# A change to a kernel

A Trainium2 kernel in raw Bass. Each change is traced through the code before it is run; then its result is given, and at the end why.

## The inputs

From the reference program:

~~~python
kernel_name = 'mk_xattn_ffn_d1_seqx_r8_200a4c'
~~~

The reference program's inputs, by name, type and shape:

~~~text
x: float32 [4, 256, 128]
ctx_1024: float32 [4, 256, 128]
L0_ffn_gate_w: float32 [128, 8]
L0_ffn_gate_b: float32 [8]
L0_ffn_w1: float32 [8, 128, 512]
L0_ffn_w3: float32 [8, 128, 512]
L0_ffn_w2: float32 [8, 512, 128]
~~~

## The kernel

This version passes the check below. Parts that the changes do not touch are left out, as marked.

~~~python
from contextlib import ExitStack
import numpy as np
import concourse.bass as bass
from concourse import mybir
P = 128
BATCH, SEQ, D = 4, 256, 128
HEADS, HEAD_DIM = 16, 8
EXPERTS, FFN, TOP_K = 8, 512, 2
EPS = 1e-5
TILES = BATCH * SEQ // P
TPB = SEQ // P
GROUPS = HEADS // 4
# ... lines 13 to 20 left out
FT = FFN // P
TOKENS = BATCH * SEQ
SLOTS = P
SLOT_TILES = TOP_K * TOKENS // SLOTS + EXPERTS - 1
SEEN = TOKENS - SEQ
EARLY = -(-(TOP_K * SEEN - EXPERTS * (SLOTS - 1)) // SLOTS)
LATER = SLOT_TILES - EARLY
PAD_TILES = SLOT_TILES - TOP_K * TOKENS // SLOTS
PADS = EXPERTS + PAD_TILES
SLOT_ROWS = EXPERTS * TOKENS + PAD_TILES * SLOTS
WEIGHT_COL, TARGET_COL = D, D + 1
ROW = D + 2
EW = 3 * FFN
ROUNDS = ((0, 4), (4, 6), (6, 8))
NEVER = 3e38
def constants():
    def high(a):
        bits = np.ascontiguousarray(a, np.float32).view(np.uint32).astype(np.uint64)
        return ((bits + 0x800) & 0xFFFFF000).astype(np.uint32).view(np.float32)
    slope = np.cumprod(np.full(HEADS, 2.0 ** (-8.0 / HEADS), np.float32), dtype=np.float32)
    token = np.arange(SEQ, dtype=np.float32).reshape(TPB, P).T[:, :, None]
    q = np.zeros((P, TPB, HEADS, 8), np.float32)
    k = np.zeros((P, TPB, HEADS, 8), np.float32)
    down = (-token * slope).astype(np.float32)
# ... lines 45 to 48 left out
    p = np.arange(P)
    fold = (p[:, None] % VHIGH == np.arange(VHIGH)) & (p[:, None] < VROWS)
    return np.concatenate([np.eye(P), np.where(p[None, :] > p[:, None], -1e30, 0.0),
                           np.where(p[:, None] > p[None, :], -1e30, 0.0),
                           q.reshape(P, -1), k.reshape(P, -1), fold], 1).astype(np.float32)
def routing_constants():
    p = np.arange(P)
    before = (p[:, None] < p[None, :]).astype(np.float32)
    first_slot = np.arange(EXPERTS) * TOKENS + 1
# ... lines 58 to 66 stand in the diff
    unused = unused.astype(np.int32).view(np.float32)
    return np.concatenate([before, np.broadcast_to(shared, (P, shared.size)),
                           targets.reshape(P, -1), unused], 1)
def build(nc, x, ctx_in, gate_w, gate_b, w1, w3, w2, consts, route, out, slots, results):
    F32, F32R, BF16 = mybir.dt.float32, mybir.dt.float32r, mybir.dt.bfloat16
    I32 = mybir.dt.int32
    ALU, ACT, AX = mybir.AluOpType, mybir.ActivationFunctionType, mybir.AxisListType
    ds = bass.ds
    with ExitStack() as stack:
        def sb(name, shape, dt=F32):
            return stack.enter_context(nc.sbuf_tensor(name, shape, dt))
        def sem(name):
            return stack.enter_context(nc.semaphore(name))
# ... lines 80 to 86 left out
        tokens = sb("tokens", [P, 4, TILES * D])
        x_in = tokens[:, 0].rearrange("p (t d) -> p t d", d=D)
        x_norm = tokens[:, 1].rearrange("p (t d) -> p t d", d=D)
        q_nat = tokens[:, 2].rearrange("p (n r) -> p n r", r=ROWS)
        k_nat = tokens[:, 3].rearrange("p (n r) -> p n r", r=ROWS)
        k_in = sb("k_in", [P, TPB, D])
        v_in = sb("v_in", [P, TPB, D])
# ... lines 94 to 100 stand in the diff
        veps = sb("veps", [P, TILES])
        power = sb("power", [P, TILES])
        rstd = sb("rstd", [P, TILES])
# ... lines 104 to 107 left out
        zeros = sb("zeros", [P, TPB * D])
# ... lines 109 to 116 left out
        attn = sb("attn", [P, TPB, HALF, HEAD_DIM])
        x_mid = sb("x_mid", [P, TILES, D])
        pads = sb("pads", [P, PADS, ROW])
# ... lines 120 to 140 stand in the diff
        n_tiles = sb("n_tiles", [P, EXPERTS])
        n_left = sb("n_left", [P, EXPERTS])
        n_up_to = sb("n_up_to", [P, EXPERTS])
# ... lines 144 to 146 left out
        first_row = sb("first_row", [P, LATER])
        passed = sb("passed", [P, LATER, EXPERTS])
        tile_expert = sb("tile_expert", [P, LATER])
        tile_first = sb("tile_first", [P, LATER])
        tile_row = sb("tile_row", [P, SLOT_TILES], I32)
        tile_weights = sb("tile_weights", [P, SLOT_TILES], I32)
        xs = sb("xs", [P, SLOT_TILES, ROW])
        xst = [sb(f"xst{i}", [P, SLOTS]) for i in range(2)]
# ... lines 155 to 157 left out
        y = sb("y", [P, SLOT_TILES, D])
        y_all = sb("y_all", [P, TILES, TOP_K, D])
        y_sum = sb("y_sum", [P, TILES, D])
# ... lines 161 to 165 left out
        g_ps = [banks[:, 0], banks[:, 1]]
        u_ps = [banks[:, 2], banks[:, 3]]
        turned = [banks[:, 4], banks[:, 5]]
# ... lines 169 to 176 stand in the diff
        tile_no = rc[:, at:at + LATER]
        at += LATER
        targets = rc[:, at:at + TILES * TOP_K].rearrange("p (t k) -> p t k", k=TOP_K)
        unused = rc[:, at + TILES * TOP_K:]
        def xs_ps(t):
            if t == 0:
                return banks[:, 1, 0:SLOTS]
            return banks[:, 6, D:D + SLOTS] if t < EARLY else banks[:, 7, 0:SLOTS]
        def round_logits(r):
            lo, hi = ROUNDS[r]
            return misc[:, SEQ:SEQ + (hi - lo) * EXPERTS].rearrange("p (t e) -> p t e", e=EXPERTS)
        def round_ranks(r):
            lo, hi = ROUNDS[r]
            bank = banks[:, 0] if r == 1 else misc
            return bank[:, SEQ:SEQ + (hi - lo + 1) * EXPERTS]\
# ... lines 192 to 204 left out
        w_in = sem("w_in")
        route_in = sem("route_in")
        pads_zeroed = sem("pads_zeroed")
        pads_ready = sem("pads_ready")
        pads_in = sem("pads_in")
# ... lines 210 to 216 stand in the diff
        masks_ready = sem("masks_ready")
        var_ready = sem("var_ready")
        rstd_ready = sem("rstd_ready")
# ... lines 220 to 239 left out
        x_kept = sem("x_kept")
        logits_done = sem("logits_done")
        logits_kept = sem("logits_kept")
        logits_shifted = sem("logits_shifted")
        gate_exp = sem("gate_exp")
        chosen_ready = sem("chosen_ready")
# ... lines 246 to 266 left out
        LAST = BATCH - 1
        @block.sync
        def _(sp):
            tiled = lambda a: a.rearrange("(n p) d -> p n d", p=P)
            sp.dma_start(x_in[:, 0:TPB], tiled(x)[:, 0:TPB]).then_inc(first_in, 16)
            sp.dma_start(k_in[:], tiled(ctx_in)[:, 0:TPB]).then_inc(k_loaded, 16)
            sp.dma_start(v_in[:], tiled(ctx_in)[:, 0:TPB]).then_inc(v_loaded, 16)
            sp.dma_start(x_in[:, TPB:], tiled(x)[:, TPB:]).then_inc(rest_in, 16)
            sp.dma_start(gate_sb[:], gate_w).then_inc(gate_in, 16)
            sp.dma_start(bias_sb[:], gate_b.partition_broadcast(P)).then_inc(gate_in, 16)
            def load_keys(b):
                sp.wait_ge(k_nat_ready, b)
                sp.dma_start(k_in[:], tiled(ctx_in)[:, ds(TPB * b, TPB)]).then_inc(k_loaded, 16)
            def load_values(b):
                sp.wait_ge(v_ready[0], b)
# ... lines 282 to 292 stand in the diff
                                          max_val=SLOT_ROWS - SLOTS)
                    sp.dma_start(xs[:, t, :], slots[ds(first, SLOTS), :]).then_inc(xs_in[t], 16)
            sp.wait_ge(rows_ready, 1)
            sp.wait_ge(slots_out[0], 16 * TOP_K * SEEN // P)
            load_slots(range(EARLY))
            sp.wait_ge(rows_ready, 2)
# ... lines 299 to 312 stand in the diff
                pe.sem_inc(s, 1)
            def stack_group(g, bank):
                for nat, at in ((q_nat, 0), (k_nat, SEQ)):
                    for t in range(TPB):
                        src = nat[:, t * HEADS + 4 * g:t * HEADS + 4 * g + 4, :]
                        last = nc.tensor.transpose(bank[:, at + t * P:at + (t + 1) * P],
                                                   src.rearrange("p h r -> p (h r)"), ident)
                last.then_inc(stacked, 1)
            def masked(banks_, mask):
                for j in range(2):
                    nc.tensor.matmul(diagonal(banks_[:, j]), cb[:, 0, :],
                                     mask.unsqueeze(1).broadcast_to([P, 2, P]),
                                     start=True, stop=False, skip_group_check=True)
            def rows_of(half, j):
                return slice(ROWS * (2 * half + j), ROWS * (2 * half + j + 1))
# ... lines 328 to 349 left out
            def values(g, half):
                sums = pv[0:VROWS, 0:SEQ]
                for j in range(2):
                    h = 4 * g + 2 * half + j
                    first, final = 2 * half + j == 0, 2 * half + j == 3
                    for t, cols, to in ((0, slice(0, SEQ), sums),
                                        (1, slice(SEQ, SEQ + P), sums[:, P:SEQ])):
# ... lines 357 to 376 left out
            def turn_x(r):
                lo, hi = ROUNDS[r]
                for t in range(lo, hi):
                    last = nc.tensor.transpose(misc[:, (t - lo) * P:(t - lo + 1) * P],
                                               xm[:, t, 0, 0:D], ident)
                last.then_inc(x_turned, 1)
            def gate(r):
                lo, hi = ROUNDS[r]
                for t in range(lo, hi):
                    last = nc.tensor.matmul(round_logits(r)[:, t - lo, :],
                                            xt[:, t * P:(t + 1) * P], gate_sb[:],
                                            start=True, stop=True, skip_group_check=True)
                last.then_inc(logits_done, 1)
            def rank(r):
                lo, hi = ROUNDS[r]
                ranks = round_ranks(r)
                nc.tensor.matmul(ranks[:, 0:hi - lo, :].rearrange("p t e -> p (t e)"), before_b[:],
                                 chosen[:, lo:hi].rearrange("p t e -> p (t e)"),
                                 start=True, stop=False, skip_group_check=True)
                for t in range(lo, hi):
                    last = nc.tensor.matmul(
                        ranks[:, t + 1 - lo:, :], ones_b[:],
                        chosen[:, t, :].unsqueeze(1).broadcast_to([P, hi - t, EXPERTS]),
                        start=False, stop=t == hi - 1, skip_group_check=True)
                last.then_inc(ranked, 1)
            zeros_b = zeros[:, 0:P // 2].bitcast(BF16)
            def keep_clock(count):
                for _ in range(count):
                    nc.tensor.matmul(banks[:, 4, SCORE_COLS:], zeros_b, zeros_b,
                                     start=True, stop=True, skip_group_check=True)
            pe.wait_ge(pool_chain, 1)
            keep_clock(48)
# ... lines 409 to 424 left out
            keep_clock(4)
# ... lines 426 to 429 left out
            keep_clock(4)
# ... lines 431 to 433 left out
            keep_clock(2)
# ... lines 435 to 438 left out
            keep_clock(6)
            pe.wait_ge(max_done[0], 3)
            scores_for_exp(0, 1)
            def sequence(b, last_one):
                for g in range(GROUPS):
                    n = 4 * b + g
                    more = [not last_one or g + ahead < GROUPS for ahead in range(4)]
# ... lines 446 to 449 left out
                    if not last_one and g == 1:
                        if b == LAST - 1:
                            pe.wait_ge(x_kept, 1)
                        pe.wait_ge(q_nat_ready, b + 2)
                        pe.wait_ge(k_nat_ready, b + 2)
                        stack_group(0, misc)
# ... lines 456 to 461 stand in the diff
                        scores_for_maxima((g + 3) % GROUPS, 0)
                    pe.wait_ge(pv_kept, after(n))
                    if g == 0:
                        pe.wait_ge(attn_done[1], after(b))
                    if g == 2 and not last_one:
# ... lines 467 to 481 stand in the diff
                        scores_for_maxima((g + 3) % GROUPS, 0)
                    if more[2]:
                        pe.wait_ge(max_split, n + 3)
                        pe.wait_ge(stack_kept, GROUPS * BATCH if last_one else n + 4)
# ... lines 486 to 493 stand in the diff
                        turn_max()
                    if more[1] and more[3]:
# ... lines 496 to 502 left out
                    if not last_one and g:
                        pe.wait_ge(q_max_ready, n + 3)
                        if b == LAST - 1 and g == 1:
                            pe.wait_ge(logits_kept, 1)
                        if b == LAST - 1 and g == 3:
                            pe.wait_ge(ranks_kept, 1)
                        stack_group(g, misc)
# ... lines 510 to 515 stand in the diff
                        turn_x(b - (LAST - 1))
            def turn_slots(t):
                pe.wait_ge(xs_in[t], 16)
# ... lines 519 to 522 left out
                nc.tensor.transpose(xs_ps(t), xs[:, t, 0:D], ident).then_inc(xs_turned, 1)
            def up(t):
# ... lines 525 to 529 left out
                for m, (ps, done) in enumerate(((g_ps[t % 2], gate_up_done), (u_ps[t % 2], up_done))):
                    nc.tensor.matmul(ps, xst[t % 2][:], weights[:, ds(own + m * FFN, FFN)],
                                     start=True, stop=True).then_inc(done, 1)
                return own
            def turn_hidden(t):
# ... lines 535 to 537 left out
                for j in range(FT):
# ... lines 539 to 541 left out
            def down(t, own):
# ... lines 543 to 547 left out
                for j in range(FT):
                    last = nc.tensor.matmul(y_ps, hid_t[t % 2][:, j * P:(j + 1) * P],
                                            weights[:, ds(own + 2 * FFN + j * D, D)],
                                            start=j == 0, stop=j == FT - 1,
                                            skip_group_check=True)
                last.then_inc(down_done, 1)
            for b in range(LAST):
                sequence(b, False)
# ... lines 556 to 561 stand in the diff
            pe.wait_ge(w_in, 16 * (2 + EXPERTS))
            own = {0: up(0)}
            turn_slots(1)
# ... lines 565 to 569 left out
            pe.wait_ge(x_kept, 3)
            gate(2)
            own[2] = up(2)
            pe.wait_ge(chosen_ready, 3)
            pe.wait_ge(logits_kept, 3)
            rank(2)
# ... lines 576 to 585 left out
            keep_clock(20)
# ... lines 587 to 599 left out
        def _(act):
# ... lines 601 to 614 left out
            def exponentials(g, half, n):
# ... lines 616 to 619 left out
                src = s2[half][:, :, 0:SCORE_COLS]
                nc.scalar.activation(probs[half][:], src, ACT.Exp)
                nc.scalar.activation(p_high[g % 2][half][:], src, ACT.Exp)\
# ... lines 623 to 636 stand in the diff
                act.wait_ge(pv_done[1], after(n + 1))
                act.wait_ge(pv_turned[g // 2], after(b))
                nc.scalar.activation(o_t[:, g, :], pv[0:VROWS, 0:SEQ], ACT.Copy)\
                    .then_inc(pv_kept, 1)
            def sequence(b, last_one):
                for g in range(GROUPS):
                    n = 4 * b + g
                    if last_one and g == GROUPS - 1:
                        keep_sums(g, b, n)
                    elif g % 2 and not last_one:
# ... lines 647 to 652 left out
                        exponentials(g + 1, 1, n + 1)
                        keep_sums(g, b, n)
                    if b >= LAST - 1 and g == 0:
# ... lines 656 to 677 stand in the diff
                nc.scalar.activation(xt[:, lo * P:hi * P], misc[:, 0:(hi - lo) * P],
                                     ACT.Copy).then_inc(x_kept, 1)
            def copy_x(b):
                act.wait_ge(x_norm_ready, b + 1)
                ts = slice(TPB * b, TPB * (b + 1))
                nc.scalar.activation(xm[:, ts, 1, 0:D], xm[:, ts, 0, 0:D], ACT.Copy)\
                    .then_inc(x_copied, 1)
# ... lines 685 to 691 stand in the diff
                if t >= 2:
                    act.wait_ge(mul_done, t - 1)
                nc.scalar.activation(silu[t % 2][:], g_ps[t % 2], ACT.Silu).then_inc(silu_done, 1)
# ... lines 695 to 705 left out
            for b in range(LAST):
                sequence(b, False)
            sequence(LAST, True)
# ... lines 709 to 713 left out
            copy_x(LAST)
            keep_slots(2)
            keep_hidden(0)
            gate_exponentials(2)
# ... lines 718 to 733 left out
        def _(pool):
            pool_steps = [0]
            def link(ins):
                pool_steps[0] += 1
                ins.then_inc(pool_chain, 1)
                pool.wait_ge(pool_chain, pool_steps[0])
# ... lines 740 to 742 left out
            def low_keys():
                nc.gpsimd.tensor_tensor(k_rows[:, :, 1, :].bitcast(F32R), k_src,
                                        k_rows[:, :, 0, :], ALU.subtract).then_inc(k_nat_ready, 1)
            def keys(b):
                pool.wait_ge(k_loaded, 16 * b + 16)
                nc.gpsimd.tensor_tensor(k_rows[:, :, 2, :].bitcast(F32R), k_src,
                                        none(TPB * HEADS), ALU.add)
                link(nc.gpsimd.tensor_tensor(k_rows[:, :, 0, :].bitcast(F32R), k_src,
                                             none(TPB * HEADS), ALU.add))
# ... lines 752 to 759 left out
            def value_columns(b, grp):
                pool.wait_ge(v_loaded, 16 * b + 16)
                for low in (False, True):
                    for t in range(TPB):
                        for i, dst in enumerate(parts(t, grp, low)):
                            at = (2 * grp + i) * 4 * HEAD_DIM
                            src = v_in[:, t, at:at + 4 * HEAD_DIM]\
# ... lines 767 to 802 left out
            nc.gpsimd.memset(pads[:], 0.0).then_inc(pads_zeroed, 1)
# ... lines 804 to 831 left out
            pool.wait_ge(pads_in, 16 * (EXPERTS + 1))
# ... lines 833 to 849 left out
        def _(dve):
# ... lines 851 to 853 left out
            def link(ins):
                steps[0] += 1
                ins.then_inc(dve_chain, 1)
                dve.wait_ge(dve_chain, steps[0])
# ... lines 858 to 862 left out
            def moments(tiles, scale):
# ... lines 864 to 866 left out
                at = slice(tiles[0], tiles[-1] + 1)
# ... lines 868 to 884 left out
            def queries(b_next):
# ... lines 886 to 888 left out
                link(nc.vector.tensor_copy(
                    rows[:, :, 0:2, :].bitcast(F32R),
                    src.unsqueeze(2).broadcast_to([P, TPB * HEADS, 2, HEAD_DIM])))
                nc.vector.tensor_tensor(rows[:, :, 2, :].bitcast(F32R), src, rows[:, :, 0, :],
                                        ALU.subtract).then_inc(q_nat_ready, 1)
            def maxima(half, count, s1=s1):
# ... lines 895 to 897 left out
                hs = slice(2 * half, 2 * half + 2)
                nc.vector.tensor_reduce(neg_max[:, 0, hs], s1[:, :, 0:P], AX.X, ALU.max,
                                        negate=True)
                return nc.vector.tensor_reduce(neg_max[:, 1, hs], s1[:, :, P:P + SEQ], AX.X,
                                               ALU.max, negate=True).then_inc(max_done[half], 1)
            def split_maxima(count):
# ... lines 904 to 908 left out
                nc.vector.tensor_tensor(max_nat[:, :, :, MAX_COL + 1].bitcast(F32R), neg_max[:],
                                        max_nat[:, :, :, MAX_COL], ALU.subtract)\
                    .then_inc(max_split, 1)
            def place_maxima(g, count):
                dve.wait_ge(max_turned, count)
                dve.wait_ge(stack_kept, count)
                nc.vector.tensor_tensor(q_max_t[:, g, :], misc[:, 0:SEQ],
                                        qk_t[:, g, 0, :].bitcast(F32), ALU.add)\
                    .then_inc(q_max_ready, 1)
            def finish_heads(b, grp, turned):
                dve.wait_ge(pv_turned[grp], after(b + 1))
                o = turned.rearrange("p t (h c) -> p t h c", c=VCOLS)
                link(nc.vector.reciprocal(r_den[:], o[:, :, :, HEAD_DIM]))
                nc.vector.tensor_tensor(
                    attn[:], o[:, :, :, 0:HEAD_DIM],
                    r_den[:].unsqueeze(3).broadcast_to([P, TPB, HALF, HEAD_DIM]), ALU.mult)\
                    .then_inc(attn_done[grp], 1)
            def add_residual(b, grp):
                dve.wait_ge(attn_done[grp], after(b + 1))
                cols = slice(grp * HALF * HEAD_DIM, (grp + 1) * HALF * HEAD_DIM)
                return nc.vector.tensor_tensor(
                    x_mid[:, ds(TPB * b, TPB), cols], attn[:].rearrange("p t h c -> p t (h c)"),
                    x_in[:, ds(TPB * b, TPB), cols], ALU.add)
            def low_probs(g, n, half=1):
                dve.wait_ge(exp_done[half], after(n + 1))
                nc.vector.tensor_tensor(p_low[g % 2][half][:], probs[half][:],
                                        p_high[g % 2][half][:].bitcast(F32), ALU.subtract)\
# ... lines 936 to 939 left out
            tile_sums(x_in, range(TPB, TILES))
            moments(range(TPB, TILES), float(HEAD_DIM))
# ... lines 942 to 951 left out
            link(x_normalised(range(7, TILES)))
            def x_mid_normalised(b):
                dve.wait_ge(rstd_ready, b + 3)
                for t in range(TPB * b, TPB * (b + 1)):
                    last = nc.vector.tensor_scalar(xm[:, t, 0, 0:D], x_mid[:, t, :],
                                                   stats[:, 2 * t:2 * t + 1], rstd[:, t:t + 1],
                                                   ALU.subtract, ALU.mult)
                last.then_inc(x_norm_ready, 1)
            def routing_constants_in():
                dve.wait_ge(route_in, 16)
# ... lines 962 to 967 stand in the diff
                nc.vector.tensor_copy(pads[:, :, TARGET_COL].bitcast(I32), unused.bitcast(I32))\
                    .then_inc(pads_ready, 1)
            def wide(r):
                lo, hi = ROUNDS[r]
                return slice(lo, hi), [P, hi - lo, EXPERTS]
            def keep_logits(r):
                ts, shape = wide(r)
                dve.wait_ge(logits_done, r + 1)
                nc.vector.tensor_tensor(logits[:, ts], round_logits(r),
                                        bias_sb[:].unsqueeze(1).broadcast_to(shape), ALU.add)\
                    .then_inc(logits_kept, 1)
            def choose(r):
                ts, shape = wide(r)
                lo, hi = ROUNDS[r]
                dve.wait_ge(logits_kept, r + 1)
# ... lines 983 to 992 stand in the diff
                                                   -NEVER)
# ... lines 994 to 1019 stand in the diff
                lo, hi = ROUNDS[r]
                before = first_slot if r == 0 else place[:, r - 1, ROUNDS[r - 1][1] - ROUNDS[r - 1][0]]
                dve.wait_ge(ranked, r + 1)
                nc.vector.tensor_tensor(place[:, r, 0:hi - lo + 1], round_ranks(r),
# ... lines 1024 to 1036 stand in the diff
                shape = [P, count, EXPERTS]
                link(nc.vector.tensor_tensor(over[:], up_to,
                                             n_each[:].unsqueeze(1).broadcast_to(square), ALU.mult))
                link(nc.vector.tensor_reduce(n_up_to[:], over[:], AX.X, ALU.add))
                link(nc.vector.tensor_tensor(
                    passed[:, 0:count], n_up_to[:].unsqueeze(1).broadcast_to(shape),
                    tile_no[:, 0:count].unsqueeze(2).broadcast_to(shape), ALU.is_le))
                link(nc.vector.tensor_reduce(tile_expert[:, 0:count], passed[:, 0:count], AX.X,
                                             ALU.add))
                nc.vector.tensor_scalar(tile_weights[:, first:first + count],
                                        tile_expert[:, 0:count], float(EXPERTS - 1), float(EW),
                                        ALU.min, ALU.mult).then_inc(table_ready, 1)
                link(nc.vector.tensor_tensor(passed[:, 0:count], passed[:, 0:count],
                                             step[:].unsqueeze(1).broadcast_to(shape), ALU.mult))
                link(nc.vector.tensor_reduce(tile_first[:, 0:count], passed[:, 0:count], AX.X,
                                             ALU.add))
                nc.vector.scalar_tensor_tensor(tile_row[:, first:first + count],
                                               tile_first[:, 0:count], float(SLOTS),
                                               first_row[:, 0:count], ALU.mult, ALU.add)\
                    .then_inc(rows_ready, 1)
            def early_tiles():
                seen = place[:, 1, ROUNDS[1][1] - ROUNDS[1][0]]
                nc.vector.tensor_scalar(first_row[:], tile_no, float(SLOTS), None, ALU.mult)
                link(nc.vector.tensor_tensor(over[:], seen.unsqueeze(2).broadcast_to(square), full,
                                             ALU.is_ge))
                link(nc.vector.tensor_reduce(n_tiles[:], over[:], AX.X, ALU.add))
                link(nc.vector.tensor_scalar(step[:], n_tiles[:], -1.0, float(EXPERTS), ALU.mult,
                                             ALU.add))
                list_tiles(n_tiles, 0, EARLY, 1)
                dve.wait_ge(rows_ready, 1)
                link(nc.vector.tensor_tensor(n_left[:], n_tiles[:], n_up_to[:], ALU.subtract))
                link(nc.vector.tensor_scalar(n_left[:], n_left[:], float(EARLY), 0.0, ALU.add,
                                             ALU.max))
                link(nc.vector.tensor_tensor(picks[:, 0:EXPERTS], n_left[:], n_tiles[:], ALU.min))
                nc.vector.tensor_scalar(first_row[:], tile_no, picks[:, 0:1], float(SLOTS),
                                        ALU.add, ALU.mult)
                link(nc.vector.scalar_tensor_tensor(steps_on[:], picks[:, 1:], float(EXPERTS),
                                                    picks[:, 0:EXPERTS], ALU.add, ALU.subtract))
            def later_tiles():
                seen = place[:, 2, ROUNDS[2][1] - ROUNDS[2][0]]
                link(nc.vector.tensor_tensor(over[:], seen.unsqueeze(2).broadcast_to(square), begun,
                                             ALU.is_gt))
                link(nc.vector.tensor_reduce(n_tiles[:], over[:], AX.X, ALU.add))
                link(nc.vector.tensor_tensor(n_left[:], n_tiles[:], picks[:, 0:EXPERTS],
                                             ALU.subtract))
                link(nc.vector.tensor_tensor(step[:], steps_on[:], n_left[:], ALU.subtract))
                list_tiles(n_left, EARLY, LATER, 2)
            def sequence(b, last_one):
                for g in range(GROUPS):
                    n = 4 * b + g
                    more = [not last_one or g + ahead < GROUPS for ahead in range(4)]
# ... lines 1088 to 1101 stand in the diff
                        queries(b + 1)
# ... lines 1103 to 1110 stand in the diff
                        finish_heads(b, g // 2, by_sums)
                        last = add_residual(b, g // 2)
                    if last_one and g >= 2:
                        finish_heads(b, g - 2, in_misc)
                        last = add_residual(b, g - 2)
                    if b == 0 and g == 0:
# ... lines 1117 to 1126 stand in the diff
                moments(range(TPB * b, TPB * (b + 1)), 1.0)
            def multiply(t):
                dve.wait_ge(up_done, t + 1)
# ... lines 1130 to 1132 left out
                nc.vector.tensor_tensor(hid[t % 2][:], silu[t % 2][:], u_ps[t % 2], ALU.mult)\
                    .then_inc(mul_done, 1)
            def result(t):
                dve.wait_ge(down_done, t + 1)
                nc.vector.tensor_scalar(y[:, t, :], y_ps, xs[:, t, WEIGHT_COL:WEIGHT_COL + 1],
                                        None, ALU.mult).then_inc(y_done, 1)
            for b in range(BATCH):
                sequence(b, b == LAST)
            x_mid_normalised(LAST)
            multiply(0)
# ... lines 1143 to 1155 stand in the diff
                if t < SLOT_TILES:
# ... lines 1157 to 1164 stand in the diff
                nc.vector.tensor_tensor(y_sum[:, ts], y_sum[:, ts], x_mid[:, ts], ALU.add)\
                    .then_inc(y_summed, 1)
_INS = ["x", "ctx_1024", "L0_ffn_gate_w", "L0_ffn_gate_b", "L0_ffn_w1", "L0_ffn_w3", "L0_ffn_w2"]
def kernel(**inputs):
# ... lines 1169 to 1171 left out
    arrays = {name: np.ascontiguousarray(inputs[name]) for name in _INS}
    for name in ("x", "ctx_1024", "L0_ffn_w2"):
        arrays[name] = arrays[name].reshape(-1, D)
# ... lines 1175 to 1177 left out
    args = [nc.dram_tensor(name, a.shape, mybir.dt.from_np(a.dtype), kind="ExternalInput").ap()
            for name, a in arrays.items()]
    out = nc.dram_tensor("out", (TOKENS, D), mybir.dt.float32, kind="ExternalOutput").ap()
    slots = nc.dram_tensor("slots", (SLOT_ROWS, ROW), mybir.dt.float32, kind="Internal").ap()
    results = nc.dram_tensor("results", (TOP_K * TOKENS + PADS * SLOTS, D), mybir.dt.float32,
                             kind="Internal").ap()
    build(nc, *args, out, slots, results)
    r = run_bass_kernel_spmd(nc, [arrays], core_ids=[0])
    return r.results[0]["out"].reshape(BATCH, SEQ, D)
~~~

## The check

Each version is built for the chip and then run in the instruction-level simulator with its race detector on. The run must end, and the outputs must be finite and agree with the reference within bounds. A version can fail by a data race, a semaphore race, a deadlock, NaN or inf, wrong values, a read of memory that it has not written, or a refusal by the build. The simulator fills memory that was never written with NaN and refuses most reads of bytes that still belong to an earlier tile. The race detector takes semaphore waits and drains, with what follows from them, as order. Queue order serves between TensorE's matmuls and transposes, except in the row-tile case below; on another engine it does not order a compute instruction's write after an earlier compute instruction's read, whatever the distance. It also counts as data races, when nothing orders them, two engines on one PSUM bank and 32-partition quadrant, reads included; two matmuls from different row tiles of one tiling mode into one bank and quadrant; and two Pool instructions in which different Q7 cores both read or both write the same 16 partitions, the cores being counted from each operand's start partition. A wait on an engine's compute instruction covers its earlier compute instructions. Most reads of SBUF or PSUM bytes last written under another tensor's name are refused, padding included.

## Change 1, to the kernel above

~~~diff
--- before.py
+++ after.py
@@ -58,9 +58,8 @@
     full = first_slot[:, None] + (np.arange(EXPERTS)[None, :] + 1) * SLOTS
     begun = first_slot[:, None] + np.arange(EXPERTS)[None, :] * SLOTS
     up_to = np.arange(EXPERTS)[:, None] >= np.arange(EXPERTS)[None, :]
-    shared = np.concatenate([first_slot, np.arange(EXPERTS) + 1, full.reshape(-1),
-                             begun.reshape(-1), up_to.reshape(-1),
-                             np.arange(LATER)]).astype(np.float32)
+    shared = np.concatenate([first_slot, full.reshape(-1), begun.reshape(-1),
+                             up_to.reshape(-1), np.arange(LATER)]).astype(np.float32)
     targets = (p[:, None, None] * TILES * TOP_K + np.arange(TILES)[None, :, None] * TOP_K
                + np.arange(TOP_K)[None, None, :]).astype(np.int32).view(np.float32)
     unused = TOKENS * TOP_K + p[:, None] * PADS + np.arange(PADS)[None, :]
@@ -94,7 +93,7 @@
         gate_sb = sb("gate_sb", [P, EXPERTS])
         bias_sb = sb("bias_sb", [P, EXPERTS])
         weights = sb("weights", [P, EXPERTS * EW])
-        n_shared = 2 * EXPERTS + 3 * EXPERTS * EXPERTS + LATER
+        n_shared = EXPERTS + 3 * EXPERTS * EXPERTS + LATER
         rc = sb("rc", [P, P + n_shared + TILES * TOP_K + PADS])
         bn = sb("bn", [P, TILES, 6])
         stats = sb("stats", [P, TILES * 2])
@@ -120,21 +119,20 @@
         xm = sb("xm", [P, TILES, TOP_K, ROW])
         xt = sb("xt", [P, TOKENS])
         logits = sb("logits", [P, TILES, EXPERTS])
-        shifted = sb("shifted", [P, TILES, EXPERTS])
-        prob = sb("prob", [P, TILES, EXPERTS])
         top = sb("top", [P, TILES, 8])
         rest = sb("rest", [P, TILES, EXPERTS])
         before_b = sb("before_b", [P, P], BF16)
         ones_b = sb("ones_b", [P, P], BF16)
         chosen = sb("chosen", [P, TILES, EXPERTS], BF16)
-        number = sb("number", [P, TILES, EXPERTS])
-        last_number = sb("last_number", [P, TILES])
-        is_last = sb("is_last", [P, TILES, EXPERTS])
-        both = sb("both", [P, TILES])
+        best = sb("best", [P, TILES, 8])
+        others = sb("others", [P, TILES, EXPERTS])
+        is_best = sb("is_best", [P, TILES, EXPERTS])
+        ratio = sb("ratio", [P, TILES])
         share = sb("share", [P, TILES])
         place = sb("place", [P, len(ROUNDS), TILES + 1, EXPERTS])
         own_place = sb("own_place", [P, TILES, EXPERTS])
-        last_place = sb("last_place", [P, TILES])
+        best_place = sb("best_place", [P, TILES])
+        at_best = sb("at_best", [P, TILES, EXPERTS])
         both_places = sb("both_places", [P, TILES])
         place_i = sb("place_i", [P, TILES, TOP_K], I32)
         over = sb("over", [P, EXPERTS, EXPERTS])
@@ -169,8 +167,7 @@
         y_ps = banks[:, 6, 0:D]
         at = P
         first_slot = rc[:, at:at + EXPERTS]
-        numbers = rc[:, at + EXPERTS:at + 2 * EXPERTS]
-        at += 2 * EXPERTS
+        at += EXPERTS
         full, begun, up_to = (rc[:, at + i * EXPERTS * EXPERTS:at + (i + 1) * EXPERTS * EXPERTS]
                               .rearrange("p (e f) -> p e f", e=EXPERTS) for i in range(3))
         at += 3 * EXPERTS * EXPERTS
@@ -210,7 +207,7 @@
         slots_out = [sem(f"slots_out{i}") for i in range(2)]
         xs_in = [sem(f"xs_in{t}") for t in range(SLOT_TILES)]
         y_out = sem("y_out")
-        y_in = [sem(f"y_in{i}") for i in range(2)]
+        y_in = [sem(f"y_in{i}") for i in range(TILES // TPB)]
         out_sem = sem("out_sem")
         dve_chain = sem("dve_chain")
         pool_chain = sem("pool_chain")
@@ -282,11 +279,32 @@
                 sp.wait_ge(v_ready[1], b)
                 sp.dma_start(v_in[:], tiled(ctx_in)[:, ds(TPB * b, TPB)]).then_inc(v_loaded, 16)
             sp.dma_start(rc[:], route).then_inc(route_in, 16)
+            def fill_pads(experts):
+                for e in experts:
+                    sp.dma_start(slots[e * TOKENS:(e + 1) * TOKENS, :]
+                                 .rearrange("(n p) c -> p n c", p=P),
+                                 pads[:, e:e + 1].broadcast_to([P, TOKENS // SLOTS, ROW]))\
+                        .then_inc(pads_in, 16)
+            raw = weights[:].rearrange("p (e m f) -> p e m f", e=EXPERTS, m=3)
+            def load_up(m, w):
+                sp.dma_start(raw[:, :, m], w.rearrange("e d f -> d e f")).then_inc(w_in, 16)
             load_keys(1)
-            for b in range(1, LAST):
-                load_values(b)
-                load_keys(b + 1)
-            load_values(LAST)
+            load_values(1)
+            sp.wait_ge(pads_ready, 1)
+            fill_pads(range(EXPERTS // 2))
+            load_keys(2)
+            fill_pads(range(EXPERTS // 2, EXPERTS))
+            sp.dma_start(slots[EXPERTS * TOKENS:, :].rearrange("(n p) c -> p n c", p=P),
+                         pads[:, EXPERTS:]).then_inc(pads_in, 16)
+            load_values(2)
+            load_up(0, w1)
+            load_keys(3)
+            load_up(1, w3)
+            load_values(3)
+            for e in range(EXPERTS):
+                sp.dma_start(raw[:, e, 2].rearrange("p (j d) -> p j d", d=D),
+                             w2.rearrange("(n p) d -> p n d", p=P)[:, e * FT:(e + 1) * FT])\
+                    .then_inc(w_in, 16)
             def load_slots(tiles):
                 for t in tiles:
                     first = sp.value_load(tile_row[0:1, t:t + 1], min_val=0,
@@ -299,14 +317,14 @@
             sp.wait_ge(slots_out[1], 16 * TOP_K * SEQ // P)
             load_slots(range(EARLY, SLOT_TILES))
             parts = results[0:TOP_K * TOKENS, :].rearrange("(p t k) d -> p t k d", p=P, k=TOP_K)
-            halves = [slice(i * TILES // 2, (i + 1) * TILES // 2) for i in range(2)]
+            pieces = [slice(i * TPB, (i + 1) * TPB) for i in range(TILES // TPB)]
             sp.wait_ge(y_out, 16 * SLOT_TILES)
-            for i, ts in enumerate(halves):
+            for i, ts in enumerate(pieces):
                 sp.dma_start(y_all[:, ts], parts[:, ts]).then_inc(y_in[i], 16)
-            for i, ts in enumerate(halves):
+            for i, ts in enumerate(pieces):
                 sp.wait_ge(y_summed, i + 1)
                 sp.dma_start(tiled(out)[:, ts], y_sum[:, ts]).then_inc(out_sem, 16)
-            sp.wait_ge(out_sem, 16 * len(halves))
+            sp.wait_ge(out_sem, 16 * len(pieces))
         @block.tensor
         def _(pe):
             for s in (*pv_done, *pv_turned):
@@ -456,6 +474,9 @@
                     if more[1] and not more[3]:
                         pe.wait_ge(exp_done[1], after(n + 1))
                         scores_for_exp((g + 1) % GROUPS, 1)
+                    if last_one and g == 1:
+                        pe.wait_ge(x_kept, 2)
+                        gate(1)
                     if more[3] and g % 2 == 0:
                         pe.wait_ge(max_done[1], n + 3)
                         pe.wait_ge(stack_kept, n + 4)
@@ -467,15 +488,11 @@
                         pe.wait_ge(attn_done[0], after(b + 1))
                     if last_one and g == 2:
                         pe.wait_ge(q_max_ready, GROUPS * BATCH)
-                        pe.wait_ge(logits_kept, 2)
                         turn_values(0, in_misc)
                     if g % 2 == 0:
                         pe.wait_ge(v_ready[g // 2], b + 1)
                     pe.wait_ge(low_done[0], n + 1)
                     values(g, 0)
-                    if last_one and g == 2:
-                        pe.wait_ge(chosen_ready, 2)
-                        rank(1)
                     if more[3] and g % 2:
                         pe.wait_ge(max_done[1], n + 3)
                         pe.wait_ge(stack_kept, n + 4)
@@ -486,8 +503,7 @@
                         if b == LAST - 1 and g == 1:
                             gate(0)
                         if last_one and g == 1:
-                            pe.wait_ge(x_kept, 2)
-                            gate(1)
+                            pe.wait_ge(logits_kept, 2)
                         if b == LAST - 1 and g == 3:
                             pe.wait_ge(chosen_ready, 1)
                             rank(0)
@@ -510,6 +526,9 @@
                     if g % 2 and not last_one:
                         pe.wait_ge(pv_kept, after(n + 1))
                         turn_values(g // 2, by_sums)
+                    if last_one and g == 1:
+                        pe.wait_ge(chosen_ready, 2)
+                        rank(1)
                     if b >= LAST - 1 and g == 0:
                         pe.wait_ge(q_max_ready, n + 3)
                         pe.wait_ge(x_norm_ready, b)
@@ -556,6 +575,7 @@
             sequence(LAST, True)
             pe.wait_ge(pv_kept, after(GROUPS * BATCH))
             turn_values(1, in_misc)
+            keep_clock(30)
             pe.wait_ge(ranks_kept, 2)
             turn_slots(0)
             pe.wait_ge(table_ready, 1)
@@ -623,14 +643,6 @@
                     .then_inc(exp_done[half], 1)
             for g, bank in enumerate((misc, banks[:, 2], banks[:, 3], banks[:, 4])):
                 keep_stack(g, bank, g + 1)
-            def load_weights():
-                raw = weights[:].rearrange("p (e m f) -> p e m f", e=EXPERTS, m=3)
-                for m, w in ((0, w1), (1, w3)):
-                    act.dma_start(raw[:, :, m], w.rearrange("e d f -> d e f")).then_inc(w_in, 16)
-                for e in range(EXPERTS):
-                    act.dma_start(raw[:, e, 2].rearrange("p (j d) -> p j d", d=D),
-                                  w2.rearrange("(n p) d -> p n d", p=P)[:, e * FT:(e + 1) * FT])\
-                        .then_inc(w_in, 16)
             for half in range(2):
                 exponentials(0, half, 0)
             def keep_sums(g, b, n):
@@ -656,22 +668,12 @@
                         keep_x(b - (LAST - 1))
                     if not last_one and g % 2 == 0:
                         keep_stack(g, misc, n + GROUPS + 1)
-                    if b == 0 and g == 1:
-                        fill_pads()
-                        load_weights()
                     if b and g == 1:
                         copy_x(b - 1)
-                    if b >= LAST - 1 and g == 2:
-                        gate_exponentials(b - (LAST - 1))
-            def fill_pads():
-                act.wait_ge(pads_ready, 1)
-                per = TOKENS // SLOTS
-                for e in range(EXPERTS):
-                    act.dma_start(slots[e * TOKENS:(e + 1) * TOKENS, :]
-                                  .rearrange("(n p) c -> p n c", p=P),
-                                  pads[:, e:e + 1].broadcast_to([P, per, ROW])).then_inc(pads_in, 16)
-                act.dma_start(slots[EXPERTS * TOKENS:, :].rearrange("(n p) c -> p n c", p=P),
-                              pads[:, EXPERTS:]).then_inc(pads_in, 16)
+                    if b == LAST - 1 and g == 2:
+                        gate_exponentials(0)
+                    if last_one and g == 1:
+                        gate_exponentials(1)
             def keep_x(r):
                 act.wait_ge(x_turned, r + 1)
                 lo, hi = ROUNDS[r]
@@ -685,7 +687,7 @@
             def gate_exponentials(r):
                 lo, hi = ROUNDS[r]
                 act.wait_ge(logits_shifted, r + 1)
-                nc.scalar.activation(prob[:, lo:hi], shifted[:, lo:hi], ACT.Exp)\
+                nc.scalar.activation(ratio[:, lo:hi], ratio[:, lo:hi], ACT.Exp)\
                     .then_inc(gate_exp, 1)
             def silu_gate(t):
                 act.wait_ge(gate_up_done, t + 1)
@@ -962,6 +964,7 @@
                 dve.wait_ge(gate_in, 32)
                 nc.vector.tensor_copy(before_b[:], rc[:, 0:P])
                 nc.vector.memset(picks[:], 0.0)
+                nc.vector.memset(best[:], NEVER)
                 link(nc.vector.tensor_copy(xm[:, :, :, TARGET_COL].bitcast(I32),
                                            targets.bitcast(I32)))
                 dve.wait_ge(pads_zeroed, 1)
@@ -983,10 +986,9 @@
                 for t in range(lo, hi):
                     last = nc.vector.max(top[:, t, :], logits[:, t, :])
                 link(last)
-                nc.vector.tensor_tensor(shifted[:, ts], logits[:, ts],
-                                        top[:, ts, 0:1].broadcast_to(shape), ALU.subtract)\
+                nc.vector.tensor_copy(best[:, ts, 0], top[:, ts, 0])
+                nc.vector.tensor_tensor(ratio[:, ts], top[:, ts, 1], top[:, ts, 0], ALU.subtract)\
                     .then_inc(logits_shifted, 1)
-                dve.wait_ge(logits_shifted, r + 1)
                 link(nc.vector.memset(top[:, ts, TOP_K:], NEVER))
                 for t in range(lo, hi):
                     last = nc.vector.match_replace(rest[:, t, :], top[:, t, :], logits[:, t, :],
@@ -994,26 +996,19 @@
                 link(last)
                 nc.vector.tensor_scalar(chosen[:, ts], rest[:, ts], -NEVER / 2, None, ALU.is_lt)\
                     .then_inc(chosen_ready, 1)
-                dve.wait_ge(chosen_ready, r + 1)
+                for t in range(lo, hi):
+                    last = nc.vector.match_replace(others[:, t, :], best[:, t, :], logits[:, t, :],
+                                                   -NEVER)
+                link(last)
+                link(nc.vector.tensor_scalar(is_best[:, ts], others[:, ts], -NEVER / 2, None,
+                                             ALU.is_lt))
             def weigh(r):
                 ts, shape = wide(r)
-                link(nc.vector.tensor_tensor(number[:, ts], chosen[:, ts],
-                                             numbers.unsqueeze(1).broadcast_to(shape), ALU.mult))
-                link(nc.vector.tensor_reduce(last_number[:, ts], number[:, ts], AX.X, ALU.max))
-                nc.vector.tensor_tensor(is_last[:, ts], number[:, ts],
-                                        last_number[:, ts].unsqueeze(2).broadcast_to(shape),
-                                        ALU.is_equal)
                 dve.wait_ge(gate_exp, r + 1)
-                link(nc.vector.tensor_tensor(prob[:, ts], prob[:, ts], chosen[:, ts], ALU.mult))
-                link(nc.vector.tensor_reduce(both[:, ts], prob[:, ts], AX.X, ALU.add))
-                link(nc.vector.tensor_tensor(is_last[:, ts], is_last[:, ts], prob[:, ts], ALU.mult))
-                link(nc.vector.tensor_reduce(last_number[:, ts], is_last[:, ts], AX.X, ALU.add))
-                nc.vector.tensor_tensor(share[:, ts], both[:, ts], last_number[:, ts],
-                                        ALU.subtract)
-                link(nc.vector.reciprocal(both[:, ts], both[:, ts]))
-                nc.vector.tensor_tensor(xm[:, ts, 0, WEIGHT_COL], last_number[:, ts], both[:, ts],
-                                        ALU.mult)
-                nc.vector.tensor_tensor(xm[:, ts, 1, WEIGHT_COL], share[:, ts], both[:, ts],
+                link(nc.vector.tensor_scalar(share[:, ts], ratio[:, ts], 1.0, None, ALU.add))
+                link(nc.vector.reciprocal(share[:, ts], share[:, ts]))
+                nc.vector.tensor_copy(xm[:, ts, 0, WEIGHT_COL], share[:, ts])
+                nc.vector.tensor_tensor(xm[:, ts, 1, WEIGHT_COL], share[:, ts], ratio[:, ts],
                                         ALU.mult).then_inc(payload_ready, 1)
             def give_places(r):
                 ts, shape = wide(r)
@@ -1024,13 +1019,15 @@
                                         before.unsqueeze(1).broadcast_to([P, hi - lo + 1, EXPERTS]),
                                         ALU.add).then_inc(ranks_kept, 1)
                 dve.wait_ge(ranks_kept, r + 1)
-                link(nc.vector.tensor_tensor(own_place[:, ts], place[:, r, 0:hi - lo],
-                                             chosen[:, ts], ALU.mult))
-                nc.vector.tensor_reduce(last_place[:, ts], own_place[:, ts], AX.X, ALU.max)
-                link(nc.vector.tensor_reduce(both_places[:, ts], own_place[:, ts], AX.X, ALU.add))
-                nc.vector.tensor_scalar(place_i[:, ts, 0], last_place[:, ts], -1.0, None, ALU.add)
+                nc.vector.tensor_tensor(own_place[:, ts], place[:, r, 0:hi - lo], chosen[:, ts],
+                                        ALU.mult)
+                link(nc.vector.tensor_tensor(at_best[:, ts], place[:, r, 0:hi - lo],
+                                             is_best[:, ts], ALU.mult))
+                nc.vector.tensor_reduce(both_places[:, ts], own_place[:, ts], AX.X, ALU.add)
+                link(nc.vector.tensor_reduce(best_place[:, ts], at_best[:, ts], AX.X, ALU.add))
+                nc.vector.tensor_scalar(place_i[:, ts, 0], best_place[:, ts], -1.0, None, ALU.add)
                 nc.vector.scalar_tensor_tensor(place_i[:, ts, 1], both_places[:, ts], -1.0,
-                                               last_place[:, ts], ALU.add, ALU.subtract)\
+                                               best_place[:, ts], ALU.add, ALU.subtract)\
                     .then_inc(placed, 1)
             square = [P, EXPERTS, EXPERTS]
             def list_tiles(n_each, first, count, signal):
@@ -1088,14 +1085,16 @@
                     if not last_one and g == 0:
                         dve.wait_ge(stacked, 4 * b + GROUPS)
                     low_probs(g, n)
+                    if last_one and g == 1:
+                        keep_logits(1)
                     if more[3]:
                         maxima(0, n + 4)
                     if more[2]:
                         place_maxima((g + 2) % GROUPS, n + 3)
+                    if b and g == 0:
+                        x_mid_normalised(b - 1)
                     if b == LAST - 1 and g == 1:
                         keep_logits(0)
-                    if last_one and g == 1:
-                        keep_logits(1)
                     if b == LAST - 1 and g == 3:
                         give_places(0)
                     if not last_one and g == 0:
@@ -1103,8 +1102,6 @@
                     if more[3]:
                         maxima(1, n + 4)
                         split_maxima(n + 4)
-                    if b and g == 0:
-                        x_mid_normalised(b - 1)
                     if last_one and g < GROUPS - 1:
                         low_probs(g + 1, n + 1, 0)
                     if not last_one and g % 2:
@@ -1117,10 +1114,12 @@
                         routing_constants_in()
                     if b >= LAST - 1 and g == 1:
                         choose(b - (LAST - 1))
-                    if b >= LAST - 1 and g == 2:
-                        weigh(b - (LAST - 1))
+                    if b == LAST - 1 and g == 2:
+                        weigh(0)
+                    if last_one and g == 1:
+                        give_places(1)
+                        weigh(1)
                     if last_one and g == 2:
-                        give_places(1)
                         early_tiles()
                 link(last)
                 tile_sums(x_mid, range(TPB * b, TPB * (b + 1)))
@@ -1143,13 +1142,13 @@
             keep_logits(2)
             choose(2)
             multiply(1)
+            give_places(2)
             weigh(2)
-            give_places(2)
             multiply(2)
-            later_tiles()
             for t in range(3, EARLY):
                 result(t - 3)
                 multiply(t)
+            later_tiles()
             for t in range(EARLY - 3, EARLY):
                 result(t)
             for t in range(EARLY, SLOT_TILES + 2):
@@ -1157,8 +1156,8 @@
                     multiply(t)
                 if t >= EARLY + 2:
                     result(t - 2)
-            for i in range(2):
-                ts = slice(i * TILES // 2, (i + 1) * TILES // 2)
+            for i in range(TILES // TPB):
+                ts = slice(i * TPB, (i + 1) * TPB)
                 dve.wait_ge(y_in[i], 16)
                 link(nc.vector.tensor_tensor(y_sum[:, ts], y_all[:, ts, 0], y_all[:, ts, 1],
                                              ALU.add))
~~~

### Trace

1. Hunks in order.
- Constants, `n_shared`, slicing: `arange(EXPERTS)+1` leaves `route` and `rc`.
- Tensors: `best`, `others`, `is_best`, `ratio`, `best_place`, `at_best` replace `shifted`, `prob`, `number`, `last_number`, `is_last`, `both`, `last_place`.
- `y_in`: four semaphores; the output goes in four pieces.
- SP: takes over pad fills and weight loads (`pads_in`, `w_in`) between and after key and value loads.
- PE: `gate(1)` earlier at g=1; `logits_kept` 2 wait before `turn_max`; `rank(1)` at the end of g=1; `keep_clock(30)` added.
- ACT: loses the DMAs; `gate_exponentials(1)` at g=1, in place on `ratio`.
- DVE: new `choose`, `weigh`, `give_places`; `x_mid_normalised`, `keep_logits(1)`, `give_places(1)`, `weigh(1)`, `later_tiles` moved; four sums.

2. Layout. `shared` holds 8 + 64·3 + LATER values and `n_shared` is `EXPERTS + 3 * EXPERTS * EXPERTS + LATER`. Both lose eight, and `at += EXPERTS` follows. The new tensors take 1088 bytes per partition against 1120 removed, so space shrinks.

3. SP order: can `sp.wait_ge(pads_ready, 1)` block something that `pads_ready` needs? It comes from `routing_constants_in` at b=0, g=0, which needs `route_in`, `gate_in` and `pads_zeroed`. The `rc` and gate loads are issued before the wait, and the zeroing is Pool's memset. Keys and values 1 are also issued earlier. `load_keys(2)` needs k_nat_ready 2, from keys 1. No cycle appears in the printed lines.

4. Counts. Pads: 4 + 4 + 1 = 9 DMAs, matching `16 * (EXPERTS + 1)`. Weights: 2 + 8, matching `16 * (2 + EXPERTS)`. Each is waited for in full, so partial increments cannot satisfy the wait. `pads_ready` follows DVE's wait on `pads_zeroed`, hence both writers of `pads` precede the DMA reads.

5. PE and DVE at the last sequence, g=0 (n=12). `turn_x(1)` waits for q_max_ready 15 and x_norm_ready 3. DVE runs `place_maxima(2, 15)`, then `x_mid_normalised(2)`, whose rstd_ready 5 follows the moments of sequence 2. Nothing in it reads maxima, so moving it ahead of `maxima(1, 16)` is harmless. ACT then keeps x, giving x_kept 2.

6. g=1 (n=13): does `gate(1)` meet another engine in `misc`? ACT's read of it is closed by `pe.wait_ge(x_kept, 2)`; DVE's earlier `place_maxima` read is closed by q_max_ready 15. DVE's `keep_logits(1)` waits for logits_done 2. PE's next visible write there, `turn_max()`, follows `pe.wait_ge(logits_kept, 2)`. The latter is also why `keep_logits(1)` had to precede `place_maxima(3, 16)`: DVE now runs low_probs, keep_logits, place_maxima, so there is no circular wait. `turn_values(0, in_misc)` at g=2 loses its wait but is later on PE than this one.

7. Could g=1 deadlock through ACT? ACT issues exponentials for group 2 and `keep_sums(1)` before `gate_exponentials(1)`. DVE's `low_probs(2, 14, 0)` gets its exp_done from those, then `choose(1)` gives logits_shifted 2 and chosen_ready 2. PE finishes values for group 1 and runs `rank(1)`; `give_places(1)` sees ranked 2, and `weigh(1)` sees gate_exp 2. None of the printed waits before these needs a DVE instruction placed after them.

8. `rank(1)` writes bank 0, columns 256 to 279. The maxima reads end at g=0 of DVE (`more[3]` is false from g=1), and chosen_ready 2 is later on DVE, so its wait covers them if that scratch includes bank 0. Its first matmul has `start=True`; the Trainium skill's PSUM page says this clears the bits over the bank's written quadrants, so later ranks accumulate properly. `up(0)` into bank 0 still follows `pe.wait_ge(ranks_kept, 2)`.

9. `keep_clock(30)` writes bank 4 past SCORE_COLS. Before it PE waits for `pv_kept` of group 16, an ACT instruction behind the last exponentials. That wait covers ACT's score reads, so the bank is quiet. The later `turn_hidden` is on PE itself.

10. `choose`, same-engine dependencies. The skill's VectorE page warns that DRAIN does not make a read after write safe. `best` is memset before a link; its column 0 copy precedes `link(nc.vector.memset(top...))`, whose wait covers it before match_replace. That memset touches columns 2 up, while the unlinked copy and subtract read columns 0 and 1, so no write follows a read of the same bytes. `chosen` is covered by the two later links; `is_best` is linked.

11. Values. match_replace with one real value and seven NEVERs replaces only the first maximum; with a tie the first match is best and `rest` loses both. ratio = exp(top1 − top0), share = 1/(1+ratio), and share·ratio for the second: the normalised pair. `at_best` sums one nonzero place; `both − 1 − best` gives the other. Place values are below 2^24, hence exact.

12. `weigh` and `give_places` links: `link(at_best)` covers `own_place`; `link(best_place)` covers `both_places`. `ratio` passes DVE to ACT by logits_shifted and back by gate_exp. `payload_ready` now follows `placed` in rounds 1 and 2; Pool's waits are left out, so that order cannot be confirmed.

13. Tail. EARLY = ceil(520/128) = 5, so DVE does result 0, multiply 3, result 1, multiply 4, then `later_tiles`. Could PE wait for tile 5 before down(1) or up(4)? PE's loop is left out. `give_places(2)` needs rank(2), which follows up(2); up(2)'s own waits are left out, but DVE's `multiply(0)` is already issued by then. The four output pieces have `y_in[0..3]`, y_summed 1 to 4 and out_sem 64.

14. Weighing: no printed line shows a fault. Riskiest is the earlier `gate(1)` in `misc`, closed by x_kept 2 before and logits_kept 2 after. The unseen Pool waits and PE tail leave some doubt about a race or hang. The forecast is a pass.

Verdict before the run: it passes the check (chance of passing: 80 in 100).

### Result

The version passed the check. It also gave the right result on a Trainium2 chip.

## Why change 1 passed

A near version failed with a data race:

~~~text
RaceCondition: Single-core race (core 0)
WRITE(rest) without proper synchronization with prior op READ(rest) which is DVE instruction #184, but this WRITE is only synchronized with DVE instructions through #183.
Prior Instruction I-4145 : DVE TensorScalarPtr wait:S[dve_chain]>=38 out=[dt.bfloat16@chosen_set:[[64, 128], [1, 32]]] in=[dt.float32@rest_set:[[64, 128], [1, 32]], -150000000000000000000000000000000000000] op0=AluOpType.is_lt reverse0=False op1=AluOpType.bypass reverse1=False apply_transpose=False is_tensor_scalar_addr=False is_scalar_tensor_tensor=False is_tensor_tensor_scan=False negate_second_output=False  update:S[chosen_ready]++1
[cut]
~~~

From that version to this one:

~~~diff
--- before.py
+++ after.py
@@ -126,4 +126,5 @@
         chosen = sb("chosen", [P, TILES, EXPERTS], BF16)
         best = sb("best", [P, TILES, 8])
+        others = sb("others", [P, TILES, EXPERTS])
         is_best = sb("is_best", [P, TILES, EXPERTS])
         ratio = sb("ratio", [P, TILES])
@@ -997,8 +998,8 @@
                     .then_inc(chosen_ready, 1)
                 for t in range(lo, hi):
-                    last = nc.vector.match_replace(rest[:, t, :], best[:, t, :], logits[:, t, :],
+                    last = nc.vector.match_replace(others[:, t, :], best[:, t, :], logits[:, t, :],
                                                    -NEVER)
                 link(last)
-                link(nc.vector.tensor_scalar(is_best[:, ts], rest[:, ts], -NEVER / 2, None,
+                link(nc.vector.tensor_scalar(is_best[:, ts], others[:, ts], -NEVER / 2, None,
                                              ALU.is_lt))
             def weigh(r):
~~~

`choose` could most easily have broken on vector-queue scratch reuse. `chosen` is made by a `tensor_scalar` that reads `rest[:, ts]`. The old `dve.wait_ge(chosen_ready, r + 1)` right after it is gone, and the second `match_replace` loop now follows with no wait on that read.

The near version let that loop write `rest`. Its message names the read: I-4145, `is_lt` on `rest_set`, 32 elements per partition, which is round 0's four tiles of eight experts. The read is instruction #184, and the write is ordered only through #183. The write's record is cut; from the differing lines it is likely the first `match_replace` of the second loop.

The deciding rule is the check's, borne out by the message: outside TensorE, queue order does not order a compute instruction's write after an earlier compute instruction's read.

This version writes `others[:, t, :]`, so nothing writes `rest` after that read within the round, and rounds use disjoint `ts`. `link(last)` then orders the `others` writes before the `is_best` read, and its wait also covers the earlier write of `chosen`. The version before the change had the `chosen_ready` wait at this place and no second writer. This version was also right on a chip; no chip run of the near version is shown.

The trace in hindsight. The forecast was right. Step 10 decided it only in part: it closed `best`, `top`, `chosen` and `is_best`, but never asked why the second `match_replace` has its own output, although the removed `chosen_ready` wait stood exactly there. Step 14 ranked the earlier `gate(1)` as the riskiest place instead. The recounts hold: 1088 against 1120 bytes, nine pad DMAs, EARLY 5, columns 256 to 279, `out_sem` 64. Step 7 rested partly on left-out ACT lines, step 8 on an unseen scratch layout ("if that scratch includes bank 0"), and steps 12 and 13 on unseen Pool waits and PE tail. The pass settles those doubts for the simulator, and the correct chip run shows no hang or wrong result there.

To carry over. When a change removes a same-engine wait on VectorE and adds a second pass nearby, list the reads that wait covered and check that each new write goes to bytes no uncovered read uses, a separate scratch tensor being one way.
